# A change to a kernel

A Trainium2 kernel in Tile. Each change is traced through the code before it is run; then its result is given, and at the end why.

## The inputs

From the reference program:

~~~python
kernel_name = 'mk_adj_resnorm_d4_adj_512_1c36ef'
~~~

The reference program's inputs, by name, type and shape:

~~~text
x: float32 [128, 128, 512]
adj: float32 [128, 128]
L0_gnn_b: float32 [128]
L1_gnn_W: float32 [512, 512]
L1_gnn_a: float32 [1024, 1]
L1_gnn_beta: float32 [1]
L2_gnn_weight: float32 [512, 512]
L2_gnn_bias: float32 [512]
L3_gnn_Wq: float32 [512, 512]
L3_gnn_bq: float32 [512]
L3_gnn_Wk: float32 [512, 512]
L3_gnn_bk: float32 [512]
L3_gnn_Wv: float32 [512, 512]
L3_gnn_bv: float32 [512]
~~~

## The kernel

This version passes the check below. Lines that stand in the diff are not repeated here, as marked.

~~~python
# ... lines 1 to 3 stand in the diff
from concourse import mybir
from concourse.masks import make_identity
from concourse._compat import with_exitstack
F32 = mybir.dt.float32
AF = mybir.ActivationFunctionType
ALU = mybir.AluOpType
AX = mybir.AxisListType
P = 128
EPS = 1e-5
# ... lines 13 to 18 stand in the diff
    tc: tile.TileContext,
    x: bass.AP,
    adj: bass.AP,
    b0: bass.AP,
    w1: bass.AP,
    a1: bass.AP,
    beta: bass.AP,
    w2: bass.AP,
    bias2: bass.AP,
    wq: bass.AP,
    bq: bass.AP,
    wk: bass.AP,
    bk: bass.AP,
    wv: bass.AP,
    bv: bass.AP,
# ... lines 34 to 79 stand in the diff
        return t
    def load_row(v, name):
        t = const.tile([P, C], F32, tag=name, name=name)
        nc.gpsimd.dma_start(out=t, in_=v.partition_broadcast(P))
        return t
    def load_col(v, n, name):
# ... lines 86 to 105 stand in the diff
    nc.vector.memset(nhalf, -0.5)
    va_bufs = []
    for i in range(NV):
        t = const.tile([P, H, HD + 1], F32, tag=f"va{i}", name=f"va{i}")
# ... lines 110 to 311 stand in the diff
                ps[:, h % 2, f, :],
                qT4[g][r : r + HD, f, j * P : (j + 1) * P],
                kT4[g][r : r + HD, f, j * P : (j + 1) * P],
# ... lines 315 to 370 stand in the diff
]
_OUTS = [((128, 128, 512), "float32")]
def kernel(**inputs):
    import numpy as _np
    import concourse.bacc as _bacc
    import concourse.tile as _tile
    from concourse import mybir as _mybir
    from concourse.bass_utils import run_bass_kernel_spmd as _run
    nc = _bacc.Bacc("TRN2", target_bir_lowering=False, num_devices=1)
    arrays, args = {}, []
    for name in _INS:
        a = _np.ascontiguousarray(inputs[name])
        arrays[f"in_{name}_dram"] = a
        args.append(nc.dram_tensor(f"in_{name}_dram", a.shape, _mybir.dt.from_np(a.dtype), kind="ExternalInput").ap())
    for i, (shape, dtype) in enumerate(_OUTS):
        dt = _mybir.dt.from_np(_np.dtype(dtype))
        args.append(nc.dram_tensor(f"out_{i}_dram", shape, dt, kind="ExternalOutput").ap())
    with _tile.TileContext(nc) as tc:
        kernel_body(tc, *args)
    r = _run(nc, [arrays], core_ids=[0])
    got = tuple(r.results[0][f"out_{i}_dram"] for i in range(len(_OUTS)))
    return got[0]
~~~

## The check

Each version is built for the chip and then run in the instruction-level simulator with its race detector on. The run must end, and the outputs must be finite and agree with the reference within bounds. A version can fail by a data race, a semaphore race, a deadlock, NaN or inf, wrong values, a read of memory that it has not written, or a refusal by the build. The simulator fills memory that was never written with NaN and refuses most reads of bytes that still belong to an earlier tile. Tile gives a tile its slot at its first write; tiles of one tag take their slots in the order in which the code first writes them, while other ready work may be reordered; a deadlock over slots is found when the kernel is built.

## Change 1, to the kernel above

~~~diff
--- before.py
+++ after.py
@@ -1,3 +1,4 @@
+import heapq
 from contextlib import ExitStack
 import concourse.bass as bass
 import concourse.tile as tile
@@ -13,6 +14,84 @@
 ALPHA = 0.2
 NEG = -1000000000.0
 GB = 4
+HOP = 0.15
+class Plan:
+    def __init__(self, bufs):
+        self.heap, self.count = [], 0
+        self.engine = {}
+        self.left = dict(bufs)
+        self.parked = {tag: [] for tag in bufs}
+        self.marks = {}
+        self.end = 0.0
+    def at(self, time, item):
+        heapq.heappush(self.heap, (time, self.count, item))
+        self.count += 1
+    def mark(self, key):
+        self.marks[key] = self.end
+    def give(self, tag):
+        self.at(self.end, tag)
+    def resume(self, gen, ready):
+        while True:
+            try:
+                want = next(gen)
+            except StopIteration:
+                return
+            if isinstance(want, str):
+                if self.left[want]:
+                    self.left[want] -= 1
+                    continue
+                self.parked[want].append((gen, ready))
+                return
+            self.at(ready, (gen, want))
+            return
+    def events(self, until):
+        while self.heap and self.heap[0][0] <= until:
+            time, _, item = heapq.heappop(self.heap)
+            if isinstance(item, str):
+                self.left[item] += 1
+                if self.parked[item]:
+                    self.left[item] -= 1
+                    gen, ready = self.parked[item].pop(0)
+                    self.end = max(ready, time)
+                    self.resume(gen, self.end)
+                continue
+            gen, (engine, us, landing) = item
+            start = max(time, self.engine.get(engine, 0.0))
+            self.engine[engine] = start + us
+            self.end = start + us + landing + HOP
+            self.resume(gen, self.end)
+    def run(self, steps, total):
+        nxt = {name: 0 for name in steps}
+        now = 0.0
+        while any(nxt[name] < total[name] for name in steps):
+            self.events(now)
+            best, later = None, []
+            for name, (place, cost, waits, bufs, fn) in steps.items():
+                b = nxt[name]
+                if b >= total[name]:
+                    continue
+                marks = [self.marks.get(key) for key in waits(b)]
+                if any(m is None for m in marks) or any(self.left[t] < n for t, n in bufs(b).items()):
+                    continue
+                if marks and max(marks) > now:
+                    later.append(max(marks))
+                elif best is None or place(b) < best[0]:
+                    best = (place(b), name, b)
+            if best is None:
+                if self.heap:
+                    later.append(self.heap[0][0])
+                now = min(later)
+                continue
+            _, name, b = best
+            place, cost, waits, bufs, fn = steps[name]
+            nxt[name] += 1
+            for tag, n in bufs(b).items():
+                self.left[tag] -= n
+            now += cost
+            self.end = now + HOP
+            gen = fn(b)
+            self.resume(gen, self.end)
+        self.events(float("inf"))
 @with_exitstack
 def kernel_body(
     ctx: ExitStack,
@@ -34,46 +113,56 @@
     out: bass.AP,
 ):
     nc = tc.nc
+    ctx.enter_context(tc.manual_schedule())
     B, N, C = x.shape
     NCC = C // P
     H, HD = 8, 64
     QS = HD ** -0.5
-    NV = 6
-    const = ctx.enter_context(tc.tile_pool(name="const", bufs=1))
-    p_mm = ctx.enter_context(tc.tile_pool(name="p_mm", bufs=4, space=bass.MemoryType.PSUM))
-    p_tr = ctx.enter_context(tc.tile_pool(name="p_tr", bufs=2, space=bass.MemoryType.PSUM))
-    p_sc = ctx.enter_context(tc.tile_pool(name="p_sc", bufs=1, space=bass.MemoryType.PSUM))
-    xin = ctx.enter_context(tc.tile_pool(name="xin", bufs=3))
-    xs = ctx.enter_context(tc.tile_pool(name="xs", bufs=2))
-    xl = ctx.enter_context(tc.tile_pool(name="xl", bufs=10))
-    hbm = ctx.enter_context(tc.tile_pool(name="hbm", bufs=3, space=bass.MemoryType.DRAM))
-    turned = ctx.enter_context(tc.tile_pool(name="turned", bufs=2))
     Q = 32
     NQ = P // Q
-    def mm_tile(name):
-        return p_mm.tile([P, 512], F32, tag="mm", name=name)
-    def turn(src, dst, n, name):
-        d = hbm.tile([NQ, Q, NQ, n * Q], F32, tag=f"turn{n}", name=f"turn_hbm_{name}")
-        for a in range(NQ):
-            nc.sync.dma_start(
-                out=d[:, :, a, :].rearrange("b c x -> c b x"),
-                in_=src[a * Q : (a + 1) * Q].rearrange("p b n r -> p b (n r)"),
-            )
-        def land():
-            t = turned.tile([P, NQ, n, Q], F32, tag=f"turn{n}", name=f"turn_{name}")
-            nc.sync.dma_start(out=t.rearrange("p a n r -> p (a n r)"), in_=d.rearrange("b c a x -> (b c) (a x)"))
-            nc.vector.transpose(dst.rearrange("p n (a c) -> p a n c", a=NQ), t)
-        return land
-    def tr_tile(name):
-        return p_tr.tile([P, 512], F32, tag="tr", name=name)
+    EARLY, LATE = GB, 2
+    sb_bufs = {
+        "x0": 3, "x1": 3, "x2": 2, "x2b": 2, "x3": 2, "x3b": 10, "xp": 3, "junk": 1,
+        "s2_bc": 2, "e": 2, "pe": 2, "att": 1, "attT": 2, "zT": 1, "yT": 1, "elu_r": 1,
+        "xT4": 2, "qT4": 2, "kT4": 2, "sm": 1, "pr": 1, "pT": 2, "o": 1,
+        "turn1": 2, "turn4": 2, "turn8": 2,
+    }
+    ps_bufs = {"mm": 4, "tr": 2, "sc": 1}
+    hbm_bufs = {"s2_hbm": 3, "turn_hbm1": 3, "turn_hbm4": 3, "turn_hbm8": 3}
+    NV = 4
+    const = ctx.enter_context(tc.tile_pool(name="const", bufs=1))
+    psum = ctx.enter_context(tc.tile_pool(name="psum", bufs=1, space=bass.MemoryType.PSUM))
+    hbm = ctx.enter_context(tc.tile_pool(name="hbm", bufs=1, space=bass.MemoryType.DRAM))
+    sb = ctx.enter_context(tc.tile_pool(name="sb", bufs=1))
+    small = ctx.enter_context(tc.tile_pool(name="small", bufs=8))
+    plan = Plan({**sb_bufs, **ps_bufs, **hbm_bufs, "va": NV})
+    def ps_tile(tag, name):
+        shape = [P, 2, H // 2, P] if tag == "sc" else [P, 512]
+        return psum.tile(shape, F32, tag=tag, name=name, bufs=ps_bufs[tag])
+    def sb_tile(tag, shape, name):
+        return sb.tile(shape, F32, tag=tag, name=name, bufs=sb_bufs[tag])
+    def get(tag, shape, name):
+        yield tag
+        return sb_tile(tag, shape, name)
+    def get_hbm(tag, shape, name):
+        yield tag
+        return hbm.tile(shape, F32, tag=tag, name=name, bufs=hbm_bufs[tag])
+    def dve(us):
+        return ("DVE", us, 0.0)
+    def act(us):
+        return ("ACT", us, 0.0)
+    def pool(us):
+        return ("POOL", us, 0.0)
+    def sp(us, landing):
+        return ("SP", us, landing)
+    adj_sb = const.tile([P, P], F32, tag="adj", name="adj_sb")
+    nc.sync.dma_start(out=adj_sb, in_=adj)
     x0 = {}
     def load_x(b):
-        x0[b] = xin.tile([P, C], F32, tag="x0", name=f"x0_{b}")
+        x0[b] = yield from get("x0", [P, C], f"x0_{b}")
+        yield sp(0.35, 2.5 if b > 2 else 7.0)
         nc.sync.dma_start(out=x0[b], in_=x[b])
-    adj_sb = const.tile([P, P], F32, tag="adj", name="adj_sb")
-    nc.sync.dma_start(out=adj_sb, in_=adj)
-    for b in range(3):
-        load_x(b)
+        plan.mark(("x0", b))
     def load_w(w, name):
         t = const.tile([P, NCC, C], F32, tag=name, name=name)
         nc.scalar.dma_start(out=t, in_=w.rearrange("(c p) f -> p c f", p=P))
@@ -86,20 +175,27 @@
         t = const.tile([P, n], F32, tag=name, name=name)
         nc.gpsimd.dma_start(out=t, in_=v.rearrange("(c p) -> p c", p=P))
         return t
+    a_flat = a1.rearrange("f o -> (f o)")
+    a_bc = []
+    for i in range(2):
+        t = sb_tile("xp", [P, C], f"a_bc{i}")
+        nc.gpsimd.dma_start(out=t, in_=a_flat[i * C : (i + 1) * C].partition_broadcast(P))
+        a_bc.append(t)
+        plan.left["xp"] -= 1
+    b0_col = load_col(b0, 1, "b0_col")
     w1_sb = load_w(w1, "w1_sb")
+    ident = const.tile([P, P], F32, tag="ident", name="ident")
+    make_identity(nc, ident)
+    beta_col = const.tile([P, 1], F32, tag="beta", name="beta_col")
+    nc.gpsimd.dma_start(out=beta_col, in_=beta.partition_broadcast(P))
     w2_sb = load_w(w2, "w2_sb")
     wv_sb = load_w(wv, "wv_sb")
     wq_sb = load_w(wq, "wq_sb")
     wk_sb = load_w(wk, "wk_sb")
     bias2_bc = load_row(bias2, "bias2_bc")
     bv_bc = load_row(bv, "bv_bc")
-    b0_col = load_col(b0, 1, "b0_col")
     bq_col = load_col(bq, NCC, "bq_col")
     bk_col = load_col(bk, NCC, "bk_col")
-    beta_col = const.tile([P, 1], F32, tag="beta", name="beta_col")
-    nc.gpsimd.dma_start(out=beta_col, in_=beta.partition_broadcast(P))
-    ident = const.tile([P, P], F32, tag="ident", name="ident")
-    make_identity(nc, ident)
     ones = const.tile([P, P], F32, tag="ones", name="ones")
     nc.vector.memset(ones, 1.0)
     nhalf = const.tile([P, 1], F32, tag="nhalf", name="nhalf")
@@ -110,202 +206,316 @@
         nc.vector.memset(t, 1.0)
         va_bufs.append(t)
     adjT = const.tile([P, P], F32, tag="adjT", name="adjT")
-    ps = tr_tile("ps_adjT")
+    ps = ps_tile("tr", "ps_adjT")
     nc.tensor.transpose(ps[:, :P], adj_sb, ident)
     nc.vector.tensor_copy(adjT, ps[:, :P])
     mask = const.tile([P, P], F32, tag="mask", name="mask")
     nc.vector.tensor_scalar(mask, adj_sb, 0.0, NEG, ALU.is_equal, ALU.mult)
     mask_bc = mask.unsqueeze(1).to_broadcast([P, H, P])
     beta_id = const.tile([P, P], F32, tag="beta_id", name="beta_id")
-    nc.vector.tensor_scalar(beta_id, ident, beta_col, None, ALU.mult)
     bq_s = const.tile([P, NCC], F32, tag="bq_s", name="bq_s")
-    nc.vector.tensor_scalar(bq_s, bq_col, QS, None, ALU.mult)
     wa_bc = [const.tile([P, C], F32, tag=f"wa_bc{i}", name=f"wa_bc{i}") for i in range(2)]
-    with tc.tile_pool(name="setup", bufs=2) as setup:
-        a_flat = a1.rearrange("f o -> (f o)")
-        for i in range(2):
-            a_bc = setup.tile([P, C], F32, tag="a_bc", name=f"a_bc{i}")
-            nc.gpsimd.dma_start(out=a_bc, in_=a_flat[i * C : (i + 1) * C].partition_broadcast(P))
-            ps = mm_tile(f"ps_wa{i}")
+    plan.engine["DVE"] = 7.0
+    def w1_a():
+        yield sp(0.0, 9.0)
+        for i in (1, 0):
+            yield "mm"
+            ps = ps_tile("mm", f"ps_wa{i}")
             for c in range(NCC):
-                junk = setup.tile([P, C], F32, tag="junk", name=f"wa_junk{i}_{c}")
-                col = setup.tile([P, 1], F32, tag="col", name=f"wa_col{i}_{c}")
+                junk = yield from get("junk", [P, C], f"wa_junk{i}_{c}")
+                dg = yield from get("att", [P, P], f"wa_diag{i}_{c}")
+                yield dve(1.1)
+                col = small.tile([P, 1], F32, tag="col", name=f"wa_col{i}_{c}")
                 nc.vector.scalar_tensor_tensor(
-                    junk, w1_sb[:, c, :], 1.0, a_bc, ALU.mult, ALU.mult, accum_out=col
+                    junk, w1_sb[:, c, :], 1.0, a_bc[i], ALU.mult, ALU.mult, accum_out=col
                 )
-                dg = setup.tile([P, P], F32, tag="diag", name=f"wa_diag{i}_{c}")
                 nc.vector.tensor_scalar(dg, ident, col, None, ALU.mult)
                 nc.tensor.matmul(ps[:, c * P : (c + 1) * P], ones, dg, start=True, stop=True)
+                plan.give("junk")
+                plan.give("att")
+            plan.give("xp")
+            yield ("PE", 0.5, 0.0)
+            yield dve(0.7)
             nc.vector.tensor_copy(wa_bc[i], ps)
-    work = ctx.enter_context(tc.tile_pool(name="work", bufs=2))
-    grp = ctx.enter_context(tc.tile_pool(name="grp", bufs=2))
-    small = ctx.enter_context(tc.tile_pool(name="small", bufs=4))
+            plan.give("mm")
+            plan.mark(("wa", i))
+        nc.vector.tensor_scalar(beta_id, ident, beta_col, None, ALU.mult)
+        nc.vector.tensor_scalar(bq_s, bq_col, QS, None, ALU.mult)
     st = [dict() for _ in range(B)]
     def layernorm(src, dst, name, on_act=True):
+        yield dve(0.86)
         stats = small.tile([P, 6], F32, tag="stats", name=f"stats_{name}")
         nc.vector.bn_stats(stats, src)
         mv = small.tile([P, 2], F32, tag="mv", name=f"mv_{name}")
         nc.vector.bn_aggr(mv, stats)
+        yield pool(0.8 if not on_act else 1.1)
         ve = small.tile([P, 1], F32, tag="ve", name=f"ve_{name}")
         nc.gpsimd.tensor_scalar(ve, mv[:, 1:2], EPS, None, ALU.add)
         rstd = small.tile([P, 1], F32, tag="rstd", name=f"rstd_{name}")
         nc.gpsimd.tensor_tensor(rstd, ve, nhalf, ALU.pow)
         if not on_act:
+            yield dve(0.55)
             nc.vector.tensor_scalar(dst, src, mv[:, 0:1], rstd, ALU.subtract, ALU.mult)
             return
         nmr = small.tile([P, 1], F32, tag="nmr", name=f"nmr_{name}")
         nc.gpsimd.tensor_scalar(nmr, mv[:, 0:1], rstd, -1.0, ALU.mult, ALU.mult)
+        yield act(0.82)
         nc.scalar.activation(dst, src, AF.Identity, bias=nmr, scale=rstd)
+        plan.give("xp")
+    def turn(src, tag, dst, n, name):
+        d = yield from get_hbm(f"turn_hbm{n}", [NQ, Q, NQ, n * Q], f"turn_hbm_{name}")
+        yield sp(1.4, {1: 4.5, 4: 3.5, 8: 3.0}[n])
+        for a in range(NQ):
+            nc.sync.dma_start(
+                out=d[:, :, a, :].rearrange("b c x -> c b x"),
+                in_=src[a * Q : (a + 1) * Q].rearrange("p b n r -> p b (n r)"),
+            )
+        plan.give(tag)
+        t = yield from get(f"turn{n}", [P, NQ, n, Q], f"turn_{name}")
+        yield sp(0.4, {1: 2.5, 4: 3.0, 8: 5.5}[n])
+        nc.sync.dma_start(out=t.rearrange("p a n r -> p (a n r)"), in_=d.rearrange("b c a x -> (b c) (a x)"))
+        plan.give(f"turn_hbm{n}")
+        yield dve({1: 0.3, 4: 0.7, 8: 1.25}[n])
+        nc.vector.transpose(dst.rearrange("p n (a c) -> p a n c", a=NQ), t)
+        plan.give(f"turn{n}")
     def l0(b):
         s = st[b]
+        x1 = sb_tile("x1", [P, C], f"x1_{b}")
         xin_b = x0.pop(b)
-        ps = mm_tile(f"psA_{b}")
+        ps = ps_tile("mm", f"psA_{b}")
         nc.tensor.matmul(ps, adjT, xin_b, start=True, stop=True)
+        yield dve(0.9)
         mx = small.tile([P, 1], F32, tag="mx0", name=f"mx0_{b}")
         nc.vector.tensor_reduce(mx, ps, AX.X, ALU.max)
         rl = small.tile([P, 1], F32, tag="rl", name=f"rl_{b}")
         nc.vector.tensor_scalar(rl, mx, b0_col, 0.0, ALU.add, ALU.max)
-        xp = work.tile([P, C], F32, tag="xp", name=f"xp0_{b}", bufs=3)
+        plan.give("mm")
+        xp = yield from get("xp", [P, C], f"xp0_{b}")
+        yield act(0.72)
         nc.scalar.activation(xp, xin_b, AF.Identity, bias=rl)
-        x1 = xs.tile([P, C], F32, tag="x1", name=f"x1_{b}", bufs=3)
-        layernorm(xp, x1, f"0_{b}")
+        plan.give("x0")
+        if b + 3 < B:
+            plan.at(plan.end, (load_x(b + 3), ("SP", 0.0, 0.0)))
+        yield from layernorm(xp, x1, f"0_{b}")
         s["x1"] = x1
         cols = []
-        for i in range(2):
-            junk = work.tile([P, C], F32, tag="junk", name=f"junk{i}_{b}", bufs=1)
+        for i in (1, 0):
+            junk = yield from get("junk", [P, C], f"junk{i}_{b}")
+            yield dve(0.78)
             col = small.tile([P, 1], F32, tag=f"s{i}", name=f"s{i}_{b}")
             nc.vector.scalar_tensor_tensor(
                 junk, x1, 1.0, wa_bc[i], ALU.mult, ALU.mult, accum_out=col
             )
+            plan.give("junk")
             cols.append(col)
-        s["s1"] = cols[0]
-        d = hbm.tile([P, 1], F32, tag="s2", name=f"s2_hbm_{b}")
-        nc.sync.dma_start(out=d, in_=cols[1])
-        s["s2_hbm"] = d
-    def l0_land(b):
-        s = st[b]
-        s2 = work.tile([P, P], F32, tag="s2_bc", name=f"s2_bc_{b}")
-        nc.sync.dma_start(out=s2, in_=s.pop("s2_hbm").rearrange("p o -> (p o)").partition_broadcast(P))
-        s["s2"] = s2
-    def l1_att(b):
-        s = st[b]
-        e = work.tile([P, P], F32, tag="e", name=f"e_{b}")
-        t = work.tile([P, P], F32, tag="e_t", name=f"e_t_{b}", bufs=1)
-        nc.vector.tensor_scalar(t, s.pop("s2"), s.pop("s1"), None, ALU.add)
-        nc.vector.scalar_tensor_tensor(e, t, ALPHA, t, ALU.mult, ALU.max)
+            if i and b < EARLY:
+                dg = yield from get("s2_bc", [P, P], f"diag_{b}")
+                yield dve(0.3)
+                nc.vector.tensor_scalar(dg, ident, col, None, ALU.mult)
+                s["diag"] = dg
+                plan.mark(("diag", b))
+        s2, s["s1"] = cols
+        if b < EARLY:
+            plan.mark(("s1", b))
+            return
+        d = yield from get_hbm("s2_hbm", [P, 1], f"s2_hbm_{b}")
+        yield sp(0.35, 7.5)
+        nc.sync.dma_start(out=d, in_=s2)
+        s2_bc = yield from get("s2_bc", [P, P], f"s2_bc_{b}")
+        yield sp(0.35, 4.0)
+        nc.sync.dma_start(out=s2_bc, in_=d.rearrange("p o -> (p o)").partition_broadcast(P))
+        plan.give("s2_hbm")
+        yield from attention(b, s2_bc, "s2_bc")
+    def l1_s2(b):
+        ps = ps_tile("tr", f"ps_s2_{b}")
+        nc.tensor.matmul(ps[:, :P], ones, st[b].pop("diag"), start=True, stop=True)
+        plan.give("s2_bc")
+        yield from attention(b, ps[:, :P], "tr")
+    def attention(b, s2_bc, tag):
+        s = st[b]
+        e = yield from get("e", [P, P], f"e_{b}")
+        yield dve(1.25)
+        nc.vector.tensor_scalar(e, s2_bc, s.pop("s1"), None, ALU.add)
+        plan.give(tag)
+        nc.vector.scalar_tensor_tensor(e, e, ALPHA, e, ALU.mult, ALU.max)
         nc.vector.tensor_tensor(e, e, adj_sb, ALU.mult)
         nm = small.tile([P, 1], F32, tag="nm1", name=f"nm1_{b}")
         nc.vector.tensor_reduce(nm, e, AX.X, ALU.max, negate=True)
-        pe = work.tile([P, P], F32, tag="pe", name=f"pe_{b}")
+        pe = yield from get("pe", [P, P], f"pe_{b}")
+        yield act(0.6)
         den = small.tile([P, 1], F32, tag="den1", name=f"den1_{b}")
         nc.scalar.activation(pe, e, AF.Exp, bias=nm, accum_out=den)
+        plan.give("e")
+        att = yield from get("att", [P, P], f"att_{b}")
+        yield dve(0.5)
         rd = small.tile([P, 1], F32, tag="rd1", name=f"rd1_{b}")
         nc.vector.reciprocal(rd, den)
-        att = work.tile([P, P], F32, tag="att", name=f"att_{b}", bufs=1)
         nc.vector.scalar_tensor_tensor(att, pe, rd, beta_id, ALU.mult, ALU.add)
-        attT = work.tile([P, 1, P], F32, tag="attT", name=f"attT_{b}")
-        s["attT_land"] = turn(att.rearrange("p (b n c) -> p b n c", b=NQ, n=1), attT, 1, f"att_{b}")
-        s["attT"] = attT
+        plan.give("pe")
+        if b < EARLY:
+            s["att"] = att
+            plan.mark(("att", b))
+            return
+        s["attT"] = yield from get("attT", [P, 1, P], f"attT_{b}")
+        yield from turn(att.rearrange("p (b n c) -> p b n c", b=NQ, n=1), "att", s["attT"], 1, f"att_{b}")
+        plan.mark(("attT", b))
     def l1_attT(b):
-        st[b].pop("attT_land")()
+        ps = ps_tile("tr", f"ps_attT_{b}")
+        nc.tensor.transpose(ps[:, :P], st[b].pop("att"), ident)
+        plan.give("att")
+        attT = yield from get("attT", [P, 1, P], f"attT_{b}")
+        yield act(0.25)
+        nc.scalar.copy(attT[:, 0, :], ps[:, :P])
+        plan.give("tr")
+        st[b]["attT"] = attT
+        plan.mark(("attT", b))
     def l1_zT(b):
         s = st[b]
         attT = s.pop("attT")[:, 0, :]
-        ps = tr_tile(f"ps_zT_{b}")
+        ps = ps_tile("tr", f"ps_zT_{b}")
         for c in range(NCC):
             nc.tensor.matmul(
                 ps[:, c * P : (c + 1) * P], s["x1"][:, c * P : (c + 1) * P], attT, start=True, stop=True
             )
-        zT = work.tile([P, C], F32, tag="zT", name=f"zT_{b}", bufs=1)
+        plan.give("attT")
+        zT = yield from get("zT", [P, C], f"zT_{b}")
+        yield act(0.6)
         nc.scalar.copy(zT, ps)
+        plan.give("tr")
         s["zT"] = zT
+        plan.mark(("zT", b))
+    def product(name, lhsT, rhs):
+        ps = ps_tile("mm", f"ps_{name}")
+        for c in range(NCC):
+            nc.tensor.matmul(ps, lhsT(c), rhs(c), start=(c == 0), stop=(c == NCC - 1))
+        return ps
     def l1_out(b):
         s = st[b]
         zT = s.pop("zT")
-        ps = mm_tile(f"ps_z_{b}")
-        for c in range(NCC):
-            nc.tensor.matmul(
-                ps, zT[:, c * P : (c + 1) * P], w1_sb[:, c, :], start=(c == 0), stop=(c == NCC - 1)
-            )
-        r = work.tile([P, C], F32, tag="elu_r", name=f"elu_r_{b}", bufs=1)
+        ps = product(f"z_{b}", lambda c: zT[:, c * P : (c + 1) * P], lambda c: w1_sb[:, c, :])
+        plan.give("zT")
+        r = yield from get("elu_r", [P, C], f"elu_r_{b}")
+        yield act(1.22)
         nc.scalar.activation(r, ps, AF.Relu, scale=-1.0)
         nc.scalar.activation(r, r, AF.Exp, scale=-1.0)
-        xp = work.tile([P, C], F32, tag="xp", name=f"xp1_{b}", bufs=3)
+        xp = yield from get("xp", [P, C], f"xp1_{b}")
+        yield dve(1.4)
         nc.vector.scalar_tensor_tensor(xp, ps, 0.0, s.pop("x1"), ALU.max, ALU.add)
+        plan.give("mm")
         nc.vector.scalar_tensor_tensor(xp, r, -1.0, xp, ALU.add, ALU.add)
-        x2 = xs.tile([P, C], F32, tag="x2", name=f"x2_{b}")
-        layernorm(xp, x2, f"1_{b}")
-        xb = xs.tile([P, C], F32, tag="x2b", name=f"x2b_{b}")
+        plan.give("x1")
+        plan.give("elu_r")
+        x2 = yield from get("x2", [P, C], f"x2_{b}")
+        yield from layernorm(xp, x2, f"1_{b}")
+        s["x2"] = x2
+        plan.mark(("x2", b))
+        xb = yield from get("x2b", [P, C], f"x2b_{b}")
+        yield pool(1.28)
         nc.gpsimd.tensor_tensor(xb, x2, bias2_bc, ALU.add)
-        s["x2"], s["x2b"] = x2, xb
+        s["x2b"] = xb
+        done_x2(b)
+    def done_x2(b):
+        st[b]["x2_uses"] = st[b].get("x2_uses", 0) + 1
+        if st[b]["x2_uses"] == 2:
+            plan.give("x2")
     def l2_yT(b):
         s = st[b]
         x2 = s.pop("x2")
-        ps = tr_tile(f"ps_yT_{b}")
+        ps = ps_tile("tr", f"ps_yT_{b}")
         for c in range(NCC):
             nc.tensor.matmul(
                 ps[:, c * P : (c + 1) * P], x2[:, c * P : (c + 1) * P], adjT, start=True, stop=True
             )
-        yT = work.tile([P, C], F32, tag="yT", name=f"yT_{b}", bufs=1)
+        done_x2(b)
+        yT = yield from get("yT", [P, C], f"yT_{b}")
+        yield act(0.6)
         nc.scalar.copy(yT, ps)
+        plan.give("tr")
         s["yT"] = yT
+        plan.mark(("yT", b))
+    xT4, qT4, kT4 = {}, {}, {}
+    uses = {}
     def l2_out(b):
         s = st[b]
         yT = s.pop("yT")
-        ps = mm_tile(f"ps_y_{b}")
-        for c in range(NCC):
-            nc.tensor.matmul(
-                ps, yT[:, c * P : (c + 1) * P], w2_sb[:, c, :], start=(c == 0), stop=(c == NCC - 1)
-            )
-        xp = work.tile([P, C], F32, tag="xp", name=f"xp2_{b}", bufs=3)
+        ps = product(f"y_{b}", lambda c: yT[:, c * P : (c + 1) * P], lambda c: w2_sb[:, c, :])
+        plan.give("yT")
+        xp = yield from get("xp", [P, C], f"xp2_{b}")
+        yield dve(0.7)
         nc.vector.tensor_tensor(xp, ps, s.pop("x2b"), ALU.add)
-        x3 = xs.tile([P, NQ, NCC, Q], F32, tag="x3", name=f"x3_{b}")
+        plan.give("mm")
+        plan.give("x2b")
         by_block = "p (n b c) -> p b n c"
-        layernorm(xp.rearrange(by_block, b=NQ, c=Q), x3, f"2_{b}")
-        xb = xl.tile([P, C], F32, tag="x3b", name=f"x3b_{b}")
-        nc.gpsimd.tensor_tensor(
-            xb.rearrange(by_block, b=NQ, c=Q), x3, bv_bc.rearrange(by_block, b=NQ, c=Q), ALU.add
-        )
-        s["x3"], s["x3b"] = x3, xb
-    xT4, qT4, kT4 = {}, {}, {}
-    def l3_xT(b):
-        s = st[b]
+        x3 = yield from get("x3", [P, C], f"x3_{b}")
+        early = b < EARLY
+        x3_n = x3 if early else x3.rearrange("p (b n c) -> p n b c", b=NQ, c=Q)
+        x3_v = x3 if early else x3.rearrange("p (b n c) -> p b n c", b=NQ, c=Q)
+        def view(t):
+            return t if early else t.rearrange(by_block, b=NQ, c=Q)
+        yield from layernorm(view(xp), x3_v, f"2_{b}")
         g, j = divmod(b, GB)
         if j == 0:
-            xT4[g] = grp.tile([P, NCC, GB, P], F32, tag="xT4", name=f"xT4_{g}")
-        s["xT_land"] = turn(s.pop("x3"), xT4[g][:, :, j, :], NCC, f"x3_{b}")
-    def l3_xT_land(b):
-        st[b].pop("xT_land")()
+            xT4[g] = yield from get("xT4", [P, NCC, GB, P], f"xT4_{g}")
+            uses[g] = 0
+        if early:
+            s["x3"] = x3
+            plan.mark(("x3", b))
+        xb = yield from get("x3b", [P, C], f"x3b_{b}")
+        yield pool(1.28)
+        nc.gpsimd.tensor_tensor(view(xb), x3_v, view(bv_bc), ALU.add)
+        s["x3b"] = xb
+        if early:
+            plan.mark(("x3b", b))
+            return
+        yield from turn(x3_v, "x3", xT4[g][:, :, j, :], NCC, f"x3_{b}")
+        plan.mark(("xT", b))
+    def l3_xT(b):
+        g, j = divmod(b, GB)
+        x3 = st[b].pop("x3")
+        ps = ps_tile("tr", f"ps_xT_{b}")
+        for c in range(NCC):
+            nc.tensor.transpose(ps[:, c * P : (c + 1) * P], x3[:, c * P : (c + 1) * P], ident)
+        plan.give("x3")
+        yield act(0.6)
+        nc.scalar.copy(xT4[g][:, :, j, :], ps.rearrange("p (c n) -> p c n", c=NCC))
+        plan.give("tr")
+        plan.mark(("xT", b))
+    def done_xT(g):
+        uses[g] += 1
+        if uses[g] == 3 * GB:
+            plan.give("xT4")
     def l3_v(b):
         g, j = divmod(b, GB)
-        ps = mm_tile(f"ps_v_{b}")
-        for c in range(NCC):
-            nc.tensor.matmul(
-                ps, xT4[g][:, c, j, :], wv_sb[:, c, :], start=(c == 0), stop=(c == NCC - 1)
+        ps = product(f"v_{b}", lambda c: xT4[g][:, c, j, :], lambda c: wv_sb[:, c, :])
+        done_xT(g)
+        yield act(0.58)
+        nc.scalar.copy(va_bufs[b % NV][:, :, 0:HD], ps.rearrange("p (h d) -> p h d", h=H))
+        plan.give("mm")
+        plan.mark(("va", b))
+    def l3_qk(n):
+        outs, w = (qT4, wq_sb) if n == "q" else (kT4, wk_sb)
+        def step(t):
+            g, f = divmod(t, GB)
+            if f == 0:
+                outs[g] = sb_tile(f"{n}T4", [P, NCC, GB * P], f"{n}T4_{g}")
+            ps = product(
+                f"{n}_{g}_{f}",
+                lambda c: w[:, c, f * P : (f + 1) * P],
+                lambda c: xT4[g][:, c, :, :].rearrange("p b n -> p (b n)"),
             )
-        nc.scalar.copy(va_bufs[b % NV][:, :, 0:HD], ps.rearrange("p (h d) -> p h d", h=H))
-    def l3_qk(g, f):
-        if f == 0:
-            qT4[g] = grp.tile([P, NCC, GB * P], F32, tag="qT4", name=f"qT4_{g}")
-            kT4[g] = grp.tile([P, NCC, GB * P], F32, tag="kT4", name=f"kT4_{g}")
-        for w, n in ((wq_sb, "q"), (wk_sb, "k")):
-            ps = mm_tile(f"ps_{n}_{g}_{f}")
-            for c in range(NCC):
-                nc.tensor.matmul(
-                    ps,
-                    w[:, c, f * P : (f + 1) * P],
-                    xT4[g][:, c, :, :].rearrange("p b n -> p (b n)"),
-                    start=(c == 0),
-                    stop=(c == NCC - 1),
-                )
+            done_xT(g)
+            yield act(0.7)
             if n == "q":
                 nc.scalar.activation(qT4[g][:, f, :], ps, AF.Identity, bias=bq_s[:, f : f + 1], scale=QS)
             else:
                 nc.scalar.activation(kT4[g][:, f, :], ps, AF.Identity, bias=bk_col[:, f : f + 1])
+            plan.give("mm")
+            plan.mark((n, g, f))
+        return step
     def l3_scores(b):
         s = st[b]
         g, j = divmod(b, GB)
-        ps = p_sc.tile([P, 2, H // 2, P], F32, tag="sc", name=f"ps_sc_{b}")
+        ps = ps_tile("sc", f"ps_sc_{b}")
         for h in range(H):
             f, r = h // 2, (h % 2) * HD
             nc.tensor.matmul(
@@ -315,56 +525,128 @@
                 start=True,
                 stop=True,
             )
-        sm = work.tile([P, H, P], F32, tag="sm", name=f"sm_{b}", bufs=1)
+        if j == GB - 1:
+            plan.give("qT4")
+            plan.give("kT4")
+        sm = yield from get("sm", [P, H, P], f"sm_{b}")
+        yield dve(1.22)
         nc.vector.tensor_tensor(sm, ps.rearrange("p e f n -> p (e f) n"), mask_bc, ALU.add)
+        plan.give("sc")
+        yield dve(1.2)
         nm = small.tile([P, H], F32, tag="nm3", name=f"nm3_{b}")
         nc.vector.tensor_reduce(nm, sm, AX.X, ALU.max, negate=True)
-        pr = work.tile([P, NQ, H, Q], F32, tag="pr", name=f"pr_{b}", bufs=1)
+        late = b >= B - LATE
+        pr = yield from get("pr", [P, H * P], f"pr_{b}")
+        pr_q = pr.rearrange("p (b h c) -> p b h c", b=NQ, h=H)
         for i in range(H):
-            nc.scalar.activation(
-                pr[:, :, i, :], sm[:, i, :].rearrange("p (b c) -> p b c", b=NQ), AF.Exp, bias=nm[:, i : i + 1]
+            yield act(0.31)
+            dst, src = pr[:, i * P : (i + 1) * P], sm[:, i, :]
+            if not late:
+                dst, src = pr_q[:, :, i, :], src.rearrange("p (b c) -> p b c", b=NQ)
+            nc.scalar.activation(dst, src, AF.Exp, bias=nm[:, i : i + 1])
+        plan.give("sm")
+        if late:
+            s["pr"] = pr
+            plan.mark(("pr", b))
+            return
+        s["pT"] = yield from get("pT", [P, H, P], f"pT_{b}")
+        yield from turn(pr_q, "pr", s["pT"], H, f"pr_{b}")
+        plan.mark(("pT", b))
+    def l3_pT(i):
+        b = B - LATE + i
+        pr = st[b].pop("pr")
+        s = st[b]
+        pss = [ps_tile("tr", f"ps_pT_{b}_{e}") for e in range(2)]
+        for e in range(2):
+            for f in range(4):
+                c = (4 * e + f) * P
+                nc.tensor.transpose(pss[e][:, f * P : (f + 1) * P], pr[:, c : c + P], ident)
+        plan.give("pr")
+        s["pT"] = yield from get("pT", [P, H, P], f"pT_{b}")
+        for e in range(2):
+            yield act(0.6) if e == 0 else dve(0.7)
+            dst = s["pT"][:, 4 * e : 4 * e + 4, :].rearrange("p f n -> p (f n)")
+            if e == 0:
+                nc.scalar.copy(dst, pss[e])
+            else:
+                nc.vector.tensor_copy(dst, pss[e])
+            plan.give("tr")
+        plan.mark(("pT", b))
+    def l3_av(i):
+        b, hh = divmod(i, 2)
+        s = st[b]
+        pT = s["pT"]
+        va = va_bufs[b % NV]
+        ps = ps_tile("mm", f"ps_av_{b}_{hh}")
+        av = ps[:, : 4 * (HD + 1)].rearrange("p (h d) -> p h d", h=4)
+        for i in range(4):
+            h = hh * 4 + i
+            nc.tensor.matmul(
+                av[:, i, :], pT[:, (h % 2) * 4 + h // 2, :], va[:, h, :], start=True, stop=True
             )
-        pT = work.tile([P, H, P], F32, tag="pT", name=f"pT_{b}", bufs=2)
-        s["pT_land"] = turn(pr, pT, H, f"pr_{b}")
-        s["pT"] = pT
-    def l3_pT(b):
-        st[b].pop("pT_land")()
-    def l3_out(b):
-        s = st[b]
-        pT = s.pop("pT")
-        va = va_bufs[b % NV]
-        o = work.tile([P, H, HD], F32, tag="o", name=f"o_{b}", bufs=1)
-        for hh in range(2):
-            ps = mm_tile(f"ps_av_{b}_{hh}")
-            av = ps[:, : 4 * (HD + 1)].rearrange("p (h d) -> p h d", h=4)
-            for i in range(4):
-                h = hh * 4 + i
-                nc.tensor.matmul(
-                    av[:, i, :], pT[:, (h % 2) * 4 + h // 2, :], va[:, h, :], start=True, stop=True
-                )
-            rd = small.tile([P, 4, 1], F32, tag="rd3", name=f"rd3_{b}_{hh}")
-            nc.vector.reciprocal(rd, av[:, :, HD : HD + 1])
-            nc.vector.tensor_tensor(
-                o[:, hh * 4 : hh * 4 + 4, :], av[:, :, 0:HD], rd.to_broadcast([P, 4, HD]), ALU.mult
-            )
-        xp = work.tile([P, C], F32, tag="xp", name=f"xp3_{b}", bufs=3)
+        if hh == 0:
+            s["o"] = sb_tile("o", [P, H, HD], f"o_{b}")
+        else:
+            plan.give("va")
+            plan.give("pT")
+        o = s["o"]
+        yield dve(0.6)
+        rd = small.tile([P, 4, 1], F32, tag="rd3", name=f"rd3_{b}_{hh}")
+        nc.vector.reciprocal(rd, av[:, :, HD : HD + 1])
+        nc.vector.tensor_tensor(
+            o[:, hh * 4 : hh * 4 + 4, :], av[:, :, 0:HD], rd.to_broadcast([P, 4, HD]), ALU.mult
+        )
+        plan.give("mm")
+        if hh == 0:
+            return
+        xp = yield from get("xp", [P, C], f"xp3_{b}")
+        yield pool(1.28)
         nc.gpsimd.tensor_tensor(xp, o.rearrange("p h d -> p (h d)"), s.pop("x3b"), ALU.add)
-        layernorm(xp, xp, f"3_{b}", on_act=False)
+        plan.give("x3b")
+        plan.give("o")
+        yield from layernorm(xp, xp, f"3_{b}", on_act=False)
+        yield sp(0.35, 2.0)
         nc.sync.dma_start(out=out[b], in_=xp)
-    steps = (
-        (l0_land, 1), (l1_attT, 2), (l3_xT_land, 4), (l3_pT, 12),
-        (l3_out, 12), (l3_scores, 11), (l2_yT, 3), (l1_zT, 2), (l0, 0), (l1_att, 1),
-        (l3_v, 7), (l1_out, 2), (l2_out, 3), (l3_xT, 3),
-    )
-    for t in range(B + 13):
-        if t + 3 < B:
-            load_x(t + 3)
-        for fn, off in steps:
-            if 0 <= t - off < B:
-                fn(t - off)
-        g, f = divmod(t - 7, GB)
-        if 0 <= g < B // GB:
-            l3_qk(g, f)
+        plan.give("xp")
+    row = ["av0", "av1", "sc", "v", "yT", "q", "y", "l0", "zT", "k", "z"]
+    turns = {"av0": 12, "av1": 12, "sc": 11, "v": 9, "yT": 3, "q": 7, "y": 3, "l0": 0, "zT": 2, "k": 7, "z": 2}
+    R = len(row)
+    def place(name):
+        return lambda b: (b + turns[name]) * R + row.index(name)
+    def need(*tags):
+        return lambda b: {t: tags.count(t) for t in tags}
+    def per_group(tag):
+        return lambda t: {"mm": 1, tag: 1} if t % GB == 0 else {"mm": 1}
+    def group(b):
+        return [("xT", GB * (b // GB) + j) for j in range(GB)]
+    early = lambda name, after: (lambda b: place(name)(b) - 0.5 + after)
+    av_place = lambda i: (i // 2 + turns["av0"]) * R + i % 2
+    steps = {
+        "l0": (place("l0"), 0.87, lambda b: [("x0", b)], need("mm", "x1"), l0),
+        "s2": (early("l0", 0.1), 0.25, lambda b: [("diag", b), ("s1", b)], need("tr"), l1_s2),
+        "attT": (early("zT", 0.0), 0.12, lambda b: [("att", b)], need("tr"), l1_attT),
+        "zT": (place("zT"), 0.9, lambda b: [("attT", b)], need("tr"), l1_zT),
+        "z": (place("z"), 3.45, lambda b: [("zT", b)], need("mm"), l1_out),
+        "yT": (place("yT"), 0.93, lambda b: [("x2", b)], need("tr"), l2_yT),
+        "y": (place("y"), 3.45, lambda b: [("yT", b)], need("mm"), l2_out),
+        "xT": (early("y", 1.0), 0.55, lambda b: [("x3", b), ("x3b", b)], need("tr"), l3_xT),
+        "v": (place("v"), 3.45, lambda b: [("xT", b)], need("mm", "va"), l3_v),
+        "q": (place("q"), 3.45, group, per_group("qT4"), l3_qk("q")),
+        "k": (place("k"), 3.45, group, per_group("kT4"), l3_qk("k")),
+        "sc": (
+            place("sc"), 1.1,
+            lambda b: [(n, b // GB, f) for n in "qk" for f in range(NCC)],
+            need("sc"), l3_scores,
+        ),
+        "pT": (lambda i: place("sc")(B - LATE + i) + 0.5, 0.9, lambda i: [("pr", B - LATE + i)], need("tr", "tr"), l3_pT),
+        "av": (av_place, 0.93, lambda i: [("pT", i // 2), ("va", i // 2)], lambda i: {"mm": 1, "o": 1 - i % 2}, l3_av),
+    }
+    total = {name: B for name in steps}
+    total.update(s2=EARLY, attT=EARLY, xT=EARLY, pT=LATE, av=2 * B)
+    for b in range(3):
+        plan.at(1.0, (load_x(b), ("SP", 0.0, 0.0)))
+    plan.at(0.0, (w1_a(), ("SP", 0.0, 0.0)))
+    plan.run(steps, total)
 _INS = [
     "x", "adj", "L0_gnn_b", "L1_gnn_W", "L1_gnn_a", "L1_gnn_beta", "L2_gnn_weight", "L2_gnn_bias",
     "L3_gnn_Wq", "L3_gnn_bq", "L3_gnn_Wk", "L3_gnn_bk", "L3_gnn_Wv", "L3_gnn_bv",
~~~

### Trace

1. The diff in order.
- `import heapq`, `HOP` and class `Plan`: a Python time model that chooses the order in which instructions are traced. It owns counts per tag, a heap, per-engine times and marks.
- Pools: `tc.manual_schedule()`; pools `psum`, `hbm`, `sb`, `small` with per-tag bufs; `NV` 6 to 4; `e_t` dropped.
- `load_x` becomes a generator. `a_bc0/1` take two of the three `xp` slots. `b0_col`, `ident` and `beta_col` are loaded earlier.
- Setup: the `wa_bc` computation becomes generator `w1_a`, with i in order 1, 0 and tags `mm`, `junk`, `att`. `beta_id` and `bq_s` are written at its end.
- `layernorm` and `turn` become generators. `l0` reads `wa_bc[1]`, then `wa_bc[0]`.
- Attention: for b < 4, s2 goes by diagonal and matmul with `ones`, and attT by a TensorE transpose. Later b go through DRAM.
- L1, L2 and L3 steps: gives and marks; early xT and the last two pT by TensorE; `l3_qk` split; `l3_av` halved.
- `steps`, `total`, three `load_x` items at 1.0, `w1_a` at 0.0, then `plan.run`.

2. PSUM space. `sc` is [128, 2, 4, 128] fp32 = 4 KiB = 2 banks. `mm` 4 + `tr` 2 + `sc` 2 = 8 banks, which is exactly what the Trainium skill's page "PSUM — Partial Sum Buffer" gives per partition. This fits.

3. GpSimd operands. The new Pool work reads `mv`, `x2`, `x3_v`, `o` and `x3b`, all in SBUF, and no PSUM tile. Early s2 comes from PSUM, but the reader is `nc.vector.tensor_scalar(e, s2_bc, ...)`, on VectorE, with one PSUM tensor input. This is legal by the same page.

4. Question: who writes `wa_bc` before `l0` reads it? The old code filled both tiles in straight Python before the first `l0`. Now the writer is `nc.vector.tensor_copy(wa_bc[i], ps)` inside `w1_a`, followed by `plan.mark(("wa", i))`. The reader is `scalar_tensor_tensor(junk, x1, 1.0, wa_bc[i], ...)` in `l0`. The waits of `l0` are `lambda b: [("x0", b)]`. No entry of `steps` names `"wa"`, so that mark gates nothing. Only the order of heap events can place the write first, so the events have to be run.

5. Start. `w1_a` is popped at 0.0 and ends at 0.15. Its `sp(0.0, 9.0)` is popped at 0.15 and ends at 9.30. It takes mm (4 to 3), junk (1 to 0) and att (1 to 0), then asks for DVE at 9.30. The loads popped at 1.0 ask for SP at 1.15. SP runs to 1.50, 1.85 and 2.20, so the x0 marks are 8.65, 9.00 and 9.35.

6. First steps. At now = 8.65 `l0(0)` is chosen; now becomes 9.52 and it asks for DVE at 9.67. Event 9.30: DVE (set to 7.0) runs 9.30 to 10.40 and c=0 is traced. Junk and att are given at 10.55, and `w1_a` parks on junk. `l0(1)` is chosen at 9.52; now becomes 10.39 and it asks for DVE at 10.54. Event 9.67: DVE 10.40 to 11.30, and `l0(0)` takes the only free `xp` and asks for ACT at 11.45. `l0(2)` is chosen at 10.39; now becomes 11.26 and it asks for DVE at 11.41. x1 is then at 0, so `l0(3)` is held.

7. Middle.
- 10.54: `l0(1)` uses DVE 11.30 to 12.20 and parks on xp.
- 10.55: `w1_a` gets junk and att; c=1 uses DVE 12.20 to 13.30; gives at 13.45.
- 11.41: `l0(2)` uses DVE 13.30 to 14.20 and parks on xp.
- 11.45: `l0(0)` ACT to 12.17; it asks for DVE (bn_stats) at 12.32.
- 12.32: DVE 14.20 to 15.06; it asks for POOL at 15.21.
- 13.45: `w1_a` c=2, DVE 15.06 to 16.16; gives at 16.31.
- 15.21: POOL 1.1 to 16.31; `l0(0)` asks for ACT at 16.46.
- 16.31: `w1_a` c=3, DVE 16.31 to 17.41, end 17.56. Junk, att and xp are given at 17.56, then `yield ("PE", 0.5, 0.0)` is queued at 17.56.
- 16.46: ACT to 17.28, end 17.43. x1 of batch 0 is traced and `l0(0)` parks on junk with ready 17.43.

8. Crossing. At 17.56 the junk give pops `l0(0)`, whose `yield dve(0.78)` is pushed at 17.56. The PE item of `w1_a` is also popped at 17.56; it runs to 18.06 and ends at 18.21. Only then is `yield dve(0.7)` pushed, at 18.21. The heap pops `l0(0)` at 17.56 before `w1_a` at 18.21. So `scalar_tensor_tensor(junk, x1, 1.0, wa_bc[1], ...)` is traced while no instruction has written `wa_bc[1]`; the copy comes after it.

9. Could slack in the sums save this? Whenever `l0(0)` is parked on junk at the give after c=3 with a ready time no later than that give's time T, it resumes at T, while the copy is requested at T + 0.5 + 0.15. Its ready time of 17.43 is before T = 17.56 and 0.78 before 18.21. No other generator is parked on junk, since `l0(1)` and `l0(2)` are still waiting for xp. The numbers come from constants in the code, so the order is the same in every build.

10. Could Tile repair the order? Dependencies follow the traced accesses. A read traced before the tile's first write has no writer to wait for, and the later copy is at most a write after read. `wa_bc` is a `const` tile with no earlier initialisation: it is only declared before `w1_a`. The bytes are unwritten for batch 0.

11. Remaining places. `beta_id` is also written only at the end of `w1_a`, and no mark guards `attention`, so it depends on event times in the same way. The va ring with `NV` = 4 is guarded by `need("mm", "va")` and the give at `hh` = 1, with ones columns written once by the memset; this closes. `qT4`/`kT4` are given at j = 3, after the score matmuls are traced; this closes. `xT4` is given at 12 uses, 4 v + 4 q + 4 k; this closes too.

12. Weighing. The `wa_bc[1]` read before its only writer is certain and falls in batch 0, ahead of any output. `beta_id` is a lesser doubt. A slot deadlock found at build was not seen in the gives traced. The simulator or the builder should meet the read of unwritten bytes of `wa_bc[1]` first; NaN downstream would be the same fault seen later. The behaviour of `tc.manual_schedule()` is left out, but the fault is in traced order and does not rest on it. The forecast is a read of memory never written.

Verdict before the run: it reads memory that it has not written, or goes out of bounds (chance of passing: 7 in 100).

### Result

The version read memory that it had not written, or went out of bounds.

~~~text
RuntimeError: Attempt to read data for sbuf tensor wa_bc1_125 (id: 32) accessed memory that's uninitialized
~~~

## Trying a fix

Steps 4 and 8 found this: `wa_bc1_125` in the message is `wa_bc[1]`, read by `l0(0)` ahead of the copy requested at 18.21. The `l0` gate must require both `"wa"` marks; since `beta_id` follows the last mark without a yield, this also covers step 11's doubt.

~~~diff
--- before.py
+++ after.py
@@ -623,5 +623,5 @@
     av_place = lambda i: (i // 2 + turns["av0"]) * R + i % 2
     steps = {
-        "l0": (place("l0"), 0.87, lambda b: [("x0", b)], need("mm", "x1"), l0),
+        "l0": (place("l0"), 0.87, lambda b: [("x0", b), ("wa", 0), ("wa", 1)], need("mm", "x1"), l0),
         "s2": (early("l0", 0.1), 0.25, lambda b: [("diag", b), ("s1", b)], need("tr"), l1_s2),
         "attT": (early("zT", 0.0), 0.12, lambda b: [("att", b)], need("tr"), l1_attT),
~~~

No `l0` is traced until `w1_a` has written both `wa_bc` tiles, and the same resume writes `beta_id` and `bq_s`. `w1_a` needs only `mm`, `junk` and `att`, which no waiting step holds, so the gate cannot block itself. No tile or space is added. The later start shifts the modelled event times, so a hidden ordering fault, such as a late `xT4`, or a slot deadlock could still show; the printed gives make that unlikely. Chance of passing: 89 in 100.

The patched version passed the check.

The run confirms that gating `l0` on both `"wa"` marks clears the failure (not run on a chip). The patch cures the fault but adds more order than needed: all of `l0` waits, though only its score products read `wa_bc`. It gives up the traced overlap of `l0`'s matmul and layernorm with `w1_a`. `beta_id` still has no mark of its own and relies on no yield following the last one; no run tested that alone.

## Why change 1 failed

The deciding rule comes from the code's own order and the message: a read emitted ahead of a tile's only writer has no write to wait for. Before the change, the setup loop was straight Python that filled both tiles before the first `l0` was traced. A chip (not run) would be harmed too, since batch 0's score would be computed from leftover SBUF bytes.

The trace in hindsight. The forecast was right. Steps 4 and 8 decided the case, and their numbers recount. Step 9 is false where it says "`l0(1)` and `l0(2)` are still waiting for xp". The `plan.give("xp")` ending batch 0's `layernorm` lands at 17.43, so `l0(1)` holds an `xp` by 17.56 and has asked for ACT. It is still not parked on `junk`, so the conclusion stands. The failing run did not settle the `beta_id` doubt of step 11. In the patched version its write is traced before any `l0`, so before any `attention`.

To carry over. When straight-line setup becomes a generator ordered by estimated times, check for every tile it writes that each reader can only be traced after the write. A mark does this, directly or through an earlier step, if the reader waits on it and no yield lets the reader in between the mark and the write; a mark that nothing consumes orders nothing.
